# A change to a kernel

A Trainium2 kernel in raw Bass. Each change is traced through the code before it is run; then its result is given, and at the end why.

## The inputs

The reference program's inputs, by name, type and shape:

~~~text
L0_attn_x3d: float32 [16, 256, 128]
L0_attn_nu_log: float32 [32]
L0_attn_theta_log: float32 [32]
L0_attn_B_re: float32 [32, 128]
L0_attn_B_im: float32 [32, 128]
L0_attn_C_re: float32 [128, 32]
L0_attn_C_im: float32 [128, 32]
L0_attn_D_mat: float32 [128, 128]
L0_attn_W1: float32 [128, 512]
L0_attn_W2: float32 [512, 128]
L0_attn_res_logit: float32 []
L0_ffn_Wg: float32 [128, 8]
L0_ffn_W1: float32 [8, 128, 512]
L0_ffn_b1: float32 [8, 512]
L0_ffn_W2: float32 [8, 512, 128]
L0_ffn_b2: float32 [8, 128]
~~~

## The kernel

This version passes the check below. Parts that the changes do not touch are left out, as marked.

~~~python
from contextlib import ExitStack
import concourse.bass as bass
from concourse import mybir
P = 128
F32 = mybir.dt.float32
F32R = mybir.dt.float32r
U32 = mybir.dt.uint32
I32 = mybir.dt.int32
ALU = mybir.AluOpType
ACT = mybir.ActivationFunctionType
AX_X = mybir.AxisListType.X
D = 128
NS = 32
H = 512
HB = H // P
E = 8
CHUNK = 512
QT = CHUNK // P
ROW = D + 2
EPS = 1e-5
ROUND = 1.5 * 2.0**23
# ... lines 22 to 32 stand in the diff
    if isinstance(value, int) and value <= 0:
        return
    eng.wait_ge(sem, value)
def build(nc, x, nu_log, theta_log, B_re, B_im, C_re, C_im, D_mat, W1, W2, res_logit,
          Wg, FW1, fb1, FW2, fb2, out):
    NSEQ, S, _ = x.shape
    T = NSEQ * S
    NCH = T // CHUNK
    NT = T // P
    assert sum(PARTS) == NCH
    tiles = [QT * n for n in PARTS]
    slots = [(2 * n * P + E * (SLOTS - 1)) // SLOTS for n in tiles]
    tile0 = [0, tiles[0]]
    slot0 = [0, slots[0]]
    MT = sum(slots)
    MMAX = max(slots)
    NTP = max(tiles)
    starts = [0, PARTS[0]]
# ... lines 51 to 53 left out
    with ctx:
        def sb(name, shape, dt=F32):
            return ctx.enter_context(nc.sbuf_tensor(name, shape, dt))
        def sem(name):
            return ctx.enter_context(nc.semaphore(name))
# ... lines 59 to 61 left out
        XT_PS, BU_PS, Y_PS, Z_PS, R_PS, LG_PS = bank[0], bank[1], bank[2], bank[5], bank[6], bank[7]
        H_PS = [bank[3], bank[4]]
        XTB_PS, ZB_PS, YB_PS = bank[0], [bank[1], bank[2]], [bank[5], bank[6]]
        ident = sb("ident", [P, P])
        ones = sb("ones", [P, P])
        before = sb("before", [P, P])
        rev = sb("rev", [P, E])
        tok = sb("tok", [P, NT])
        dump = sb("dump", [P, MT * SQ])
        jio = sb("jio", [P, MMAX])
        restart = sb("restart", [P, E * NTP])
        zeros = sb("zeros", [P, 4 * ROW])
# ... lines 74 to 80 left out
        exps = sb("exps", [P, 4])
        negnu = sb("negnu", [P, 1])
        decay = sb("decay", [P, 1])
        om = sb("om", [P, 1])
# ... lines 85 to 91 stand in the diff
        tin = sb("tin", [P, S])
        rdec = sb("rdec", [P, 2, S])
        sgl = sb("sgl", [P, 4])
        ball, dm = early[:, 0:P], early[:, P:2 * P]
        cc = early[:, 2 * P:4 * P].rearrange("p (a n) -> p a n", a=2)
        cre, cim = early[:, 4 * P:4 * P + NS], early[:, 4 * P + NS:4 * P + 2 * NS]
# ... lines 98 to 104 left out
        fst = late[:, 2 * CHUNK:4 * CHUNK].rearrange("p (a h) -> p a h", a=2)
# ... lines 106 to 108 left out
        work = sb("work", [P, max(YO * SLOTS, 11 * CHUNK)])
        pt, ut, qc, qs = (work[:, n * CHUNK:(n + 1) * CHUNK] for n in range(4))
        xr = work[:, 4 * CHUNK:6 * CHUNK].rearrange("p (k q d) -> p k q d", k=2, q=QT)
        xt32 = work[:, 6 * CHUNK:9 * CHUNK].rearrange("p (k n) -> p k n", k=3)
        aw_st = work[:, 9 * CHUNK:11 * CHUNK].rearrange("p (a h) -> p a h", a=2)
        yo = work[:, 0:YO * SLOTS].rearrange("p (m q d) -> p m q d", m=YO, q=SQ)
# ... lines 115 to 123 left out
        rstd = sb("rstd", [P, NT])
        nmr = sb("nmr", [P, QT])
        rows = sb("rows", [P, 2, NT, ROW])
        bst = rows[0:E, 0].rearrange("p t r -> p (t r)")[:, 0:H + D]
        lg = sb("lg", [P, NT, E])
        m12 = sb("m12", [P, 2, NTP])
        s12 = sb("s12", [P, 2, NTP])
        n = NTP * E
        oh = late[:, 0:2 * n].rearrange("p (k t e) -> p k t e", k=2, e=E)
        lg2, dst = (late[:, i * n:(i + 1) * n].rearrange("p (t e) -> p t e", e=E) for i in (2, 3))
        hits, incl = (late[:, i * n:(i + 1) * n] for i in (4, 5))
        eq, sc = (early[:, i * n:(i + 1) * n].rearrange("p (t e) -> p t e", e=E) for i in range(2))
        dk = sb("dk", [P, 2, NTP])
        slot_i = sb("slot_i", [P, 2, NT], U32)
        xin, xex = (early[:, 2 * n + i * NTP * (E + 1):2 * n + (i + 1) * NTP * (E + 1)] for i in range(2))
        den = sb("den", [P, NTP])
        rden = sb("rden", [P, NTP])
        cnt = sb("cnt", [P, 8, E])
        at = 2 * n + 2 * NTP * (E + 1)
        cmp = early[:, at:at + MMAX * E].rearrange("p (m e) -> p m e", e=E)
        ej = sb("ej", [P, MMAX])
        ej7 = sb("ej7", [P, MMAX])
# ... lines 146 to 152 stand in the diff
        wslot = sb("wslot", [P, MT * SQ])
        dest = sb("dest", [P, MT * SQ], U32)
        sent = rows[:, 1].rearrange("p t r -> p (t r)")
        def y01(c):
            place, at = (sent, c) if c < PARTS[0] else (work, c - PARTS[0])
            return place[:, 2 * at * CHUNK:2 * (at + 1) * CHUNK].rearrange("p (a n) -> p a n", a=2)
        r3, res = (late[:, n * 2 * CHUNK:(n + 1) * 2 * CHUNK].rearrange("p (k q d) -> p k q d", k=2, q=QT) for n in range(2))
        f_st6 = early[:, 0:12 * QT].rearrange("p (k q n) -> p k q n", k=2, q=QT)
        f_mv = early[:, 12 * QT:16 * QT].rearrange("p (k q n) -> p k q n", k=2, q=QT)
        f_var, f_nmean, f_rstd, f_nmr = (early[:, n * QT:(n + 2) * QT].rearrange("p (k q) -> p k q", k=2) for n in range(16, 24, 2))
        SUM_PS = ZB_PS
        names = """zero_ready const_ready par_loaded b_loaded aw_loaded
            exps_ready negnu_ready decay_ready om_ready gam_ready dve_link pool_link ones_ready sig_exp cs_ready
            tables_ready ball_ready cc_ready setup_t setup_sb w_ready wgm_ready wgc_ready fw_hi fw_lo
            xT_ready xt_sb x_hi x_lo bu_ready p_ready u_ready q_ready y_ready y_hi y_lo
            pre_a h_act hh_ready hl_ready z_ready r_ready st_ready mv_ready ve_ready rstd_ready nmr_ready
            rt_ready row0_ready row1_ready lg_ready lg_sb
            hits_ready rank_ready rank_sb xin_ready xex_ready route_ready
            dispatched0 dispatched1 prefilled bias_loaded biasT_ready fbias_ready
            xTb_ready meta_ready w1use_ready w2use_ready xb_hi xb_lo preb_ready gelu_b hbh_ready hbh1_ready hbl_ready
            zb_ready yt_ready yT_ready yo_ready returned0 returned1
            f_sum f_r f_st f_mv f_ve f_rstd f_nmr f_res""".split()
        sm = {n: sem(n) for n in names}
        xr_loaded = [sem(f"xr_loaded{i}") for i in range(2)]
        fst_loaded = [sem(f"fst_loaded{i}") for i in range(2)]
        xb_loaded = [sem(f"xb_loaded{i}") for i in range(2)]
        y01_loaded = [sem(f"y01_loaded{i}") for i in range(NCH)]
        stored = [sem(f"stored{i}") for i in range(2)]
        NFW = 2 * E
        def fw_src(n):
            return FW1[n] if n < E else FW2[n - E].rearrange("(c p) d -> p c d", p=P)
        def fw_stage(n):
            return fst[:, n % 2, :]
# ... lines 186 to 194 left out
        def _(sp):
            def over_states(src):
                return bass.AP(tensor=src.tensor, offset=0, ap=[[0, 4], [1, NS], [1, 1]])
            sp.dma_start(logs[:, 0:1], over_states(theta_log)).then_inc(sm["par_loaded"], 16)
            sp.dma_start(logs[:, 1:2], over_states(nu_log)).then_inc(sm["par_loaded"], 16)
            sp.dma_start(logs[:, 2:3], bass.AP(tensor=res_logit.tensor, offset=0, ap=[[0, P], [1, 1]])).then_inc(sm["par_loaded"], 16)
            for k in range(4):
                sp.dma_start(ball[k * NS:(k + 1) * NS, :], B_re if k in (0, 3) else B_im).then_inc(sm["b_loaded"], 16)
            sp.dma_start(xr[:, 0], x_t[0]).then_inc(xr_loaded[0], 16)
            sp.dma_start(cre[:], C_re).then_inc(sm["b_loaded"], 16)
            sp.dma_start(cim[:], C_im).then_inc(sm["b_loaded"], 16)
            sp.dma_start(dm[:], D_mat).then_inc(sm["b_loaded"], 16)
            sp.dma_start(xr[:, 1], x_t[1]).then_inc(xr_loaded[1], 16)
            sp.dma_start(aw_st[:, 0, :], W1).then_inc(sm["aw_loaded"], 16)
            sp.dma_start(aw_st[:, 1, :].rearrange("p (c d) -> p c d", c=HB),
                         W2.rearrange("(c p) d -> p c d", p=P)).then_inc(sm["aw_loaded"], 16)
            sp.dma_start(wg[:], Wg).then_inc(sm["bias_loaded"], 16)
            sp.dma_start(bst[:, 0:H], fb1).then_inc(sm["bias_loaded"], 16)
            sp.dma_start(bst[:, H:H + D], fb2).then_inc(sm["bias_loaded"], 16)
            def weights(n):
                wait(sp, sm["fw_lo"], n - 1)
                sp.dma_start(fw_stage_in(n), fw_src(n)).then_inc(fst_loaded[n % 2], 16)
            for n in range(2):
                weights(n)
            blocks = MT * SQ // 4
            sp.wait_ge(sm["zero_ready"], 1)
            padding = slots_d.rearrange("(p a b) r -> p a (b r)", p=P, b=4)
            def x_load(c):
                sp.wait_ge(sm["xT_ready"], c - 1)
                sp.dma_start(xr[:, c % 2], x_t[c]).then_inc(xr_loaded[c % 2], 16)
            x_load(2)
            x_load(3)
            for c in range(NCH):
                if c < PADS:
# ... lines 229 to 235 stand in the diff
            sp.wait_ge(sm["fw_lo"], NFW)
            def load(g, k):
                wait(sp, sm["xTb_ready"], g - 1)
                wait(sp, sm["meta_ready"], g - 1)
                sp.dma_start(xb[:, k], slots_d[bass.ds(g * SLOTS, SLOTS), :].rearrange("(q p) r -> p q r", p=P)).then_inc(xb_loaded[k], 16)
            def loads(a, b):
# ... lines 242 to 244 left out
                with sp.Fori(0, (b - a) // 2) as i:
                    for k in range(2):
                        load(2 * i + (a + k), (a + k) % 2)
            sp.wait_ge(sm["dispatched0"], 16 * 2 * tiles[0])
            load(0, 0)
            load(1, 1)
            loads(2, slot0[1])
            sp.wait_ge(sm["dispatched1"], 16 * 2 * tiles[1])
            loads(slot0[1], MT)
            def results(c):
                src = results_d[0:2 * T, :].rearrange("(a c q p) d -> c a p q d", a=2, q=QT, p=P)[c]
                for a in range(2):
                    sp.dma_start(y01(c)[:, a].rearrange("p (q d) -> p q d", q=QT), src[a]).then_inc(y01_loaded[c], 16)
            sp.wait_ge(sm["returned0"], 16 * SQ * slots[0])
            for c in range(PARTS[0]):
                results(c)
            sp.wait_ge(sm["returned1"], 16 * SQ * slots[1])
            for c in range(PARTS[0], NCH):
                results(c)
            for c in range(NCH):
                sp.wait_ge(sm["f_res"], c + 1)
                sp.dma_start(out_t[c], res[:, c % 2]).then_inc(stored[c % 2], 16)
            for k in range(2):
                sp.wait_ge(stored[k], 16 * (NCH // 2))
            sp.wait_ge(sm["prefilled"], 16 * PADS)
        @block.gpsimd
        def _(pool):
# ... lines 272 to 276 left out
            pool.iota(steps[:], [[1, S]], base=0, channel_multiplier=0, allow_small_or_imprecise_dtypes=True).then_inc(sm["const_ready"], 1)
# ... lines 278 to 281 left out
            pool.tensor_tensor(negnu[:], exps[:, 1:2], minus[:, 0:1], ALU.mult).then_inc(sm["negnu_ready"], 1)
# ... lines 283 to 288 left out
            pool.tensor_tensor(exps[:, 2:3], logs[:, 2:3], minus[:, 0:1], ALU.mult).then_inc(sm["pool_link"], 1)
# ... lines 290 to 293 left out
            pool.memset(restart[:], 1.0).then_inc(sm["pool_link"], 1)
# ... lines 295 to 299 left out
            pool.iota(rev[:], [[-1, E]], base=E, channel_multiplier=0, allow_small_or_imprecise_dtypes=True)
            pool.iota(tok[:], [[P, NT]], base=0, channel_multiplier=1, allow_small_or_imprecise_dtypes=True)
            pool.iota(dump[:], [[P, MT * SQ]], base=2 * T, channel_multiplier=1, allow_small_or_imprecise_dtypes=True)
            pool.iota(jio[:], [[1, MMAX]], base=0, channel_multiplier=0, allow_small_or_imprecise_dtypes=True)
            pool.memset(restart[:, :].rearrange("p (e t) -> p e t", e=E)[:, :, 0:1], 0.0).then_inc(sm["const_ready"], 1)
            def weights(n):
# ... lines 306 to 308 left out
                pool.tensor_tensor(fw_dst(n, 1), fw_stage(n), fw_dst(n, 0).bitcast(F32), ALU.subtract).then_inc(sm["fw_lo"], 1)
            def norm(c):
                pool.wait_ge(sm["mv_ready"], QT * (c + 1))
                wait(pool, sm["row0_ready"], c)
                pool.tensor_tensor(var_e[:], mv[:, :, 1], epss[:, 0:4], ALU.add).then_inc(sm["ve_ready"], 1)
                pool.tensor_tensor(nmean[:], mv[:, :, 0], minus[:], ALU.mult)
                pool.wait_ge(sm["ve_ready"], c + 1)
                pool.tensor_tensor(rstd[:, QT * c:QT * (c + 1)], var_e[:], mhalves[:], ALU.pow).then_inc(sm["rstd_ready"], 1)
                pool.wait_ge(sm["rstd_ready"], c + 1)
                pool.tensor_tensor(nmr[:], nmean[:], rstd[:, QT * c:QT * (c + 1)], ALU.mult).then_inc(sm["nmr_ready"], 1)
            def dispatch(p, i):
                for k in range(2):
                    pool.indirect_dma_start(out=slots_d, out_offset=bass.IndirectOffsetOnAxis(ap=slot_i[:, k, i:i + 1], axis=0),
                                            in_=rows[:, k, i, :], in_offset=None).then_inc(sm[f"dispatched{p}"], 16)
            def send_back(p, j):
                g = slot0[p] + j
                pool.wait_ge(sm["yo_ready"], g + 1)
# ... lines 326 to 344 stand in the diff
            pool.wait_ge(sm["route_ready"], 2)
            pool.wait_ge(sm["row1_ready"], NCH)
            for i in range(tile0[1], NT):
                dispatch(1, i)
            for p in range(2):
                for j in range(slots[p]):
                    send_back(p, j)
            def final_norm(c, k):
                pool.wait_ge(sm["f_mv"], QT * c + QT)
                wait(pool, sm["f_res"], c - 1)
                pool.tensor_tensor(f_var[:, k], f_mv[:, k, :, 1], epss[:, 4:8], ALU.add).then_inc(sm["f_ve"], 1)
                pool.tensor_tensor(f_nmean[:, k], f_mv[:, k, :, 0], minus[:], ALU.mult)
                pool.wait_ge(sm["f_ve"], c + 1)
                pool.tensor_tensor(f_rstd[:, k], f_var[:, k], mhalves[:], ALU.pow).then_inc(sm["f_rstd"], 1)
                pool.wait_ge(sm["f_rstd"], c + 1)
                pool.tensor_tensor(f_nmr[:, k], f_nmean[:, k], f_rstd[:, k], ALU.mult).then_inc(sm["f_nmr"], 1)
            for c in range(NCH):
                final_norm(c, c % 2)
        @block.scalar
        def _(act):
# ... lines 365 to 368 left out
            def rows_of(c):
                act.wait_ge(sm["nmr_ready"], c + 1)
                for q in range(QT):
                    i = QT * c + q
                    last = act.activation(rows[:, 0, i, 0:D], R_PS[:, q * D:(q + 1) * D], ACT.Identity, bias=nmr[:, q:q + 1], scale=rstd[:, i:i + 1])
                last.then_inc(sm["row0_ready"], 1)
                act.wait_ge(sm["row0_ready"], c + 1)
                act.copy(rows[:, 1, QT * c:QT * (c + 1), 0:D], rows[:, 0, QT * c:QT * (c + 1), 0:D]).then_inc(sm["row1_ready"], 1)
# ... lines 377 to 380 left out
            def x_high(g, k):
                act.wait_ge(sm["xTb_ready"], g + 1)
                wait(act, sm["preb_ready"], HB * (g - 1))
                act.copy(xbt_h[k], XTB_PS[:, 0:SLOTS]).then_inc(sm["xb_hi"], 1)
# ... lines 385 to 401 left out
            def softmax_exp(p):
                act.wait_ge(sm["xin_ready"], p + 1)
                n = tiles[p] * (E + 1)
                act.activation(xex[:, 0:n], xin[:, 0:n], ACT.Exp).then_inc(sm["xex_ready"], 1)
# ... lines 406 to 423 left out
            def evacuate(g, k):
                act.wait_ge(sm["zb_ready"], HB * (g + 1))
                wait(act, sm["yT_ready"], g)
                act.activation(yt[:, 0:SLOTS], ZB_PS[k][:, 0:SLOTS], ACT.Identity,
                               bias=buse[:, k, HB:HB + 1]).then_inc(sm["yt_ready"], 1)
            def step(g, k, now, prev, nxt, far):
                if prev and not now:
                    evacuate(g - 1, 1 - k)
                if now:
                    act.wait_ge(sm["w2use_ready"], g + 1)
                    for b in range(HB):
                        act.wait_ge(sm["preb_ready"], HB * g + (b + 1))
                        wait(act, sm["hbl_ready"], HB * g + (b - 1))
                        act.activation(h32[:, b % 2, 0:SLOTS], H_PS[b % 2][:, 0:SLOTS], ACT.Gelu,
                                       bias=buse[:, k, b:b + 1]).then_inc(sm["gelu_b"], 1)
                        if b % 2 == 0:
                            act.wait_ge(sm["gelu_b"], HB * g + (b + 1))
                            wait(act, sm["zb_ready"], HB * g + (b + 1 - HB))
                            act.copy(ht_h[b], h32[:, b % 2, 0:SLOTS]).then_inc(sm["hbh_ready"], 1)
# ... lines 443 to 446 left out
                if prev:
                    act.wait_ge(sm["yT_ready"], g)
                    act.wait_ge(sm["meta_ready"], g)
                    for q in range(SQ):
                        i = (g - 1) * SQ + q
                        w = wslot[:, i:i + 1] if isinstance(i, int) else wslot[:, bass.ds(i, 1)]
                        last = act.activation(row_of_yo(g - 1, q), YB_PS[1 - k][:, q * D:(q + 1) * D], ACT.Copy, scale=w)
                    last.then_inc(sm["yo_ready"], 1)
            def row_of_yo(g, q):
                if isinstance(g, int):
                    return yo[:, g % YO, q, :]
                return yo[:, bass.ds(g % YO, 1), q, :].rearrange("p a d -> p (a d)")
# ... lines 459 to 469 stand in the diff
                wait(act, stored[k], 8 * (c - k))
                for q in range(QT):
                    last = act.activation(res[:, k, q, :], r3[:, k, q, :], ACT.Identity, bias=f_nmr[:, k, q:q + 1], scale=f_rstd[:, k, q:q + 1])
                last.then_inc(sm["f_res"], 1)
            for c in range(NCH):
                final_apply(c, c % 2)
        @block.vector
        def _(dve):
            chain = [0]
            def link(ins):
                chain[0] += 1
                ins.then_inc(sm["dve_link"], 1)
                dve.wait_ge(sm["dve_link"], chain[0])
            dve.wait_ge(sm["exps_ready"], 1)
            link(dve.tensor_scalar(turn[:, 0:1], exps[:, 0:1], 0.15915494309189535, None, ALU.mult))
            link(dve.tensor_scalar(turn[:, 1:2], turn[:, 0:1], ROUND, -ROUND, ALU.add, ALU.add))
            link(dve.tensor_tensor(turn[:, 0:1], turn[:, 0:1], turn[:, 1:2], ALU.subtract))
            link(dve.tensor_scalar(turn[:, 2:3], turn[:, 0:1], ROUND15, -ROUND15, ALU.add, ALU.add))
            link(dve.tensor_tensor(turn[:, 3:4], turn[:, 0:1], turn[:, 2:3], ALU.subtract))
            dve.wait_ge(sm["decay_ready"], 1)
            link(dve.tensor_tensor(om[:], decay[:], decay[:], ALU.mult))
            dve.tensor_scalar(om[:], om[:], -1.0, 1.0, ALU.mult, ALU.add).then_inc(sm["om_ready"], 1)
            dve.wait_ge(sm["const_ready"], 1)
            link(dve.tensor_scalar(ph[:, 0, :], steps[:], turn[:, 2:3], None, ALU.mult))
# ... lines 494 to 498 left out
            dve.tensor_tensor(ph[:, :, :], ph2[:, :, :], cs[:, :, :], ALU.subtract).then_inc(sm["tables_ready"], 1)
# ... lines 500 to 506 left out
            dve.tensor_tensor(dt_l[:], Z_PS[:, P:2 * P], dt_h[:].bitcast(F32), ALU.subtract).then_inc(sm["setup_sb"], 1)
# ... lines 508 to 511 left out
            dve.tensor_tensor(w2_l, aw_st[:, 1, :], w2_h.bitcast(F32), ALU.subtract).then_inc(sm["w_ready"], 1)
# ... lines 513 to 525 left out
            def x_split(c):
# ... lines 527 to 530 left out
                dve.tensor_tensor(xt_l[:, c % 2, :], xt32[:, c % 3, :], xt_h[:, c % 2, :].bitcast(F32), ALU.subtract).then_inc(sm["x_lo"], 1)
            def turn_in(c):
                dve.wait_ge(sm["bu_ready"], c + 1)
                dve.tensor_tensor(two(pt), two(BU_PS[:, :]), both(tin[:, :]), ALU.mult).then_inc(sm["p_ready"], 1)
                dve.wait_ge(sm["p_ready"], c + 1)
                dve.tensor_tensor_scan(ut, rdec[:, :, :].rearrange("p a s -> p (a s)"), pt, 0.0, ALU.mult, ALU.add).then_inc(sm["u_ready"], 1)
            def turn_back(c, n):
                dve.wait_ge(sm["u_ready"], c + 1)
                wait(dve, sm["y_ready"], c)
                dve.tensor_tensor(two((qc, qs)[n]), two(ut), both(cs[:, n, :]), ALU.mult).then_inc(sm["q_ready"], 1)
            def hidden_low(c, b):
                dve.wait_ge(sm["hh_ready"], HB * c + b + 1)
                dve.tensor_tensor(h_l[:, b, :], h32[:, b % 2, :], h_h[:, b, :].bitcast(F32), ALU.subtract).then_inc(sm["hl_ready"], 1)
            def stats(c):
                dve.wait_ge(sm["rt_ready"], c + 1)
                for q in range(QT):
                    dve.bn_stats(st6[:, q, :], R_PS[:, q * D:(q + 1) * D]).then_inc(sm["st_ready"], 1)
# ... lines 548 to 552 left out
            def logits(c):
                dve.wait_ge(sm["lg_ready"], c + 1)
                dve.tensor_copy(lg[:, QT * c:QT * (c + 1), :].rearrange("p q e -> p (q e)"), LG_PS[:, 0:QT * E]).then_inc(sm["lg_sb"], 1)
            def y_low(c):
                dve.wait_ge(sm["y_hi"], c + 1)
                dve.tensor_tensor(y_l[:], Y_PS[:], y_h[:].bitcast(F32), ALU.subtract).then_inc(sm["y_lo"], 1)
# ... lines 559 to 564 stand in the diff
                hidden_low(c, 1)
                if c + 2 < NCH:
                    x_split(c + 2)
                hidden_low(c, 2)
# ... lines 569 to 574 stand in the diff
                    y_low(c + 1)
                dve.wait_ge(sm["z_ready"], HB * (c + 1))
                wait(dve, sm["rt_ready"], c)
                dve.scalar_tensor_tensor(out=rt[:], in0=Z_PS[:], scalar=sgl[:, 2:3], in1=xt32[:, c % 3, :],
                                         op0=ALU.mult, op1=ALU.add).then_inc(sm["r_ready"], 1)
                if c == NCH - 1:
                    meta(0, 0)
                    x_low(0, 0)
# ... lines 583 to 618 stand in the diff
                link(dve.tensor_scalar(cnt[:, 1, :], cnt[:, 7, :], 1.0 / SLOTS, (SLOTS - 1) / 2 / SLOTS, ALU.mult, ALU.add))
                link(dve.tensor_scalar(cnt[:, 2, :], cnt[:, 1, :], ROUND, -ROUND, ALU.add, ALU.add))
# ... lines 621 to 646 stand in the diff
            turn_back(0, 1)
            x_split(1)
            dve.wait_ge(sm["wgm_ready"], 1)
            dve.scalar_tensor_tensor(out=wgc[:], in0=LG_PS[:, 0:E], scalar=-1.0 / D, in1=wg[:], op0=ALU.mult, op1=ALU.add).then_inc(sm["wgc_ready"], 1)
# ... lines 651 to 655 left out
            def experts_of(g, n):
                at = expert[0:1, g:g + n] if isinstance(g, int) else expert[0:1, bass.ds(g, n)]
                return nc.values_load_multi_w_load_instructions(at, engines=[mybir.EngineType.DVE], min_val=0, max_val=E - 1)[1]
# ... lines 659 to 664 left out
            def weights2(g, k, e):
                wait(dve, sm["zb_ready"], HB * (g - 1))
                part_of_weights(k, e, 1)
                wait(dve, sm["yt_ready"], g - 1)
                dve.tensor_copy(buse[:, k, :], fbias[:, bass.ds(e, 1), :].rearrange("p a b -> p (a b)")).then_inc(sm["w2use_ready"], 1)
            def meta(g, k):
# ... lines 671 to 673 left out
                dve.tensor_tensor(cut(dest), xb[:, k, :, D], cut(dump), ALU.add)
                dve.tensor_copy(cut(wslot), xb[:, k, :, D + 1]).then_inc(sm["meta_ready"], 1)
            def x_low(g, k):
                dve.wait_ge(sm["xb_hi"], g + 1)
                dve.tensor_tensor(xbt_l[k], XTB_PS[:, 0:SLOTS], xbt_h[k].bitcast(F32), ALU.subtract).then_inc(sm["xb_lo"], 1)
            def step(g, k, now, prev, nxt, far):
                if now:
                    for b in range(HB):
                        if b % 2:
                            dve.wait_ge(sm["gelu_b"], HB * g + (b + 1))
                            wait(dve, sm["zb_ready"], HB * g + (b + 1 - HB))
                            dve.tensor_copy(ht_h[b], h32[:, b % 2, 0:SLOTS]).then_inc(sm["hbh1_ready"], 1)
# ... lines 686 to 688 left out
                        dve.tensor_tensor(ht_l[b], h32[:, b % 2, 0:SLOTS], ht_h[b].bitcast(F32), ALU.subtract).then_inc(sm["hbl_ready"], 1)
# ... lines 690 to 692 left out
                            x_low(g + 1, 1 - k)
                            weights2(g + 1, 1 - k, e[0])
                            meta(g + 1, 1 - k)
                        if b == 3 and far:
# ... lines 697 to 705 stand in the diff
            weights1(1, 1, e[1])
            def last_stats():
# ... lines 708 to 714 stand in the diff
                x1 = rows[:, 0, QT * c:QT * (c + 1), 0:D]
                dve.tensor_tensor(r3[:, k], SUM_PS[k][:, :].rearrange("p (q d) -> p q d", q=QT), x1, ALU.add).then_inc(sm["f_r"], 1)
                dve.wait_ge(sm["f_r"], c + 1)
                for q in range(QT):
# ... lines 719 to 723 left out
            for c in range(NCH):
                final(c, c % 2)
        @block.tensor
        def _(pe):
# ... lines 728 to 735 left out
            def products(out_, wh, wl, xh, xl, start, stop):
# ... lines 737 to 739 left out
            def x_transposed(c):
                pe.wait_ge(xr_loaded[c % 2], 16 * (c // 2 + 1))
                wait(pe, sm["xt_sb"], c)
                for q in range(QT):
                    last = pe.transpose(XT_PS[:, q * P:(q + 1) * P], xr[:, c % 2, q, :], ident[:])
                last.then_inc(sm["xT_ready"], 1)
# ... lines 746 to 749 left out
            def logits(c):
                pe.wait_ge(sm["r_ready"], c + 1)
                wait(pe, sm["lg_sb"], c)
                if c == PARTS[0] + 1:
                    pe.wait_ge(sm["rank_sb"], 1)
                for q in range(QT):
                    last = mm(LG_PS[:, q * E:(q + 1) * E], rt[:, q * P:(q + 1) * P], wgc[:], start=True, stop=True)
                last.then_inc(sm["lg_ready"], 1)
            def r_transposed(c):
                wait(pe, sm["row0_ready"], c)
                for q in range(QT):
                    last = pe.transpose(R_PS[:, q * D:(q + 1) * D], rt[:, q * P:(q + 1) * P], ident[:])
                last.then_inc(sm["rt_ready"], 1)
# ... lines 763 to 768 left out
            def chunk(c):
                pe.wait_ge(sm["y_lo"], c + 1)
                for b in range(HB):
                    wait(pe, sm["h_act"], HB * c + b - 1)
                    products(H_PS[b % 2][:], w1_h[:, b * P:(b + 1) * P], w1_l[:, b * P:(b + 1) * P], y_h[:], y_l[:],
# ... lines 774 to 779 stand in the diff
                    if b == 2 and c >= 1:
                        logits(c - 1)
                if c + 1 < NCH:
                    outputs(c + 1)
                wait(pe, sm["r_ready"], c)
                for b in range(HB):
                    if b == 2 and c + 2 < NCH:
                        inputs(c + 2)
                    if b == 3 and c == NCH - 1:
# ... lines 789 to 792 left out
                    products(Z_PS[:], w2_h[:, b * D:(b + 1) * D], w2_l[:, b * D:(b + 1) * D], h_h[:, b, :], h_l[:, b, :],
                             b == 0, b == HB - 1).then_inc(sm["z_ready"], 1)
            def ranks(p):
                pe.wait_ge(sm["const_ready"], 4)
                pe.wait_ge(sm["hits_ready"], p + 1)
                mm(LG_PS[:, 0:E], before[:], cnt[:, 0, :], start=True, stop=True)
                mm(LG_PS[:, E:2 * E], ones[:], cnt[:, 0, :], start=True, stop=True).then_inc(sm["rank_ready"], 1)
# ... lines 800 to 806 left out
            for b in range(HB + 1):
                last = pe.transpose(H_PS[0][:, b * E:(b + 1) * E], bst[:, b * P:(b + 1) * P], ident[0:E, 0:E])
            last.then_inc(sm["biasT_ready"], 1)
# ... lines 810 to 814 left out
            def xt(g, k):
                wait_loaded(pe, g, k)
                wait(pe, sm["xb_lo"], g)
                for q in range(SQ):
                    last = pe.transpose(XTB_PS[:, q * P:(q + 1) * P], xb[:, k, q, 0:D], ident[:])
                last.then_inc(sm["xTb_ready"], 1)
            def hidden(g, k, b):
                wait(pe, sm["gelu_b"], HB * g + (b - 1))
                products(H_PS[b % 2][:, 0:SLOTS], wuse[k][:, 0, b * P:(b + 1) * P], wuse[k][:, 1, b * P:(b + 1) * P],
                         xbt_h[k], xbt_l[k], True, True).then_inc(sm["preb_ready"], 1)
            def step(g, k, now, prev, nxt, far):
# ... lines 826 to 828 left out
                if prev:
                    pe.wait_ge(sm["yt_ready"], g)
                    wait(pe, sm["yo_ready"], g - 2)
                    for q in range(SQ):
                        last = pe.transpose(YB_PS[1 - k][:, q * D:(q + 1) * D], yt[:, q * P:(q + 1) * P], ident[:])
                    last.then_inc(sm["yT_ready"], 1)
                if now:
                    pe.wait_ge(sm["w2use_ready"], g + 1)
                    for b in range(HB):
# ... lines 838 to 840 left out
                            hidden(g + 1, 1 - k, 0)
                            hidden(g + 1, 1 - k, 1)
                        if b == 3 and far:
                            xt(g + 2, k)
# ... lines 845 to 853 stand in the diff
            pe.wait_ge(sm["xb_lo"], 1)
            hidden(0, 0, 0)
            hidden(0, 0, 1)
            xt(1, 1)
# ... lines 858 to 864 stand in the diff
                mm(SUM_PS[k][:], ident[:], y01(c)[:, 0], start=True, stop=False)
                mm(SUM_PS[k][:], ident[:], y01(c)[:, 1], start=False, stop=True).then_inc(sm["f_sum"], 1)
            for c in range(NCH):
                final_sum(c, c % 2)
def walk(eng, M, step, cuts):
    def one(g):
# ... lines 871 to 877 stand in the diff
    for a, b in zip(at, at[1:]):
        if a in cuts:
            cuts[a]()
        if b - a >= 2:
            with eng.Fori(0, (b - a) // 2) as i:
                for k in range(2):
                    step(2 * i + (a + k), (a + k) % 2, True, True, True, True)
        if (b - a) % 2:
            step(b - 1, (b - 1) % 2, True, True, True, True)
    one(M - 2)
    one(M - 1)
    one(M)
# ... lines 890 to 911 left out
~~~

## The check

Each version is built for the chip and then run in the instruction-level simulator with its race detector on. The run must end, and the outputs must be finite and agree with the reference within bounds. A version can fail by a data race, a semaphore race, a deadlock, NaN or inf, wrong values, a read of memory that it has not written, or a refusal by the build. The simulator fills memory that was never written with NaN and refuses most reads of bytes that still belong to an earlier tile. The race detector takes semaphore waits and drains, with what follows from them, as order. Queue order serves between TensorE's matmuls and transposes, except in the row-tile case below; on another engine it does not order a compute instruction's write after an earlier compute instruction's read, whatever the distance. It also counts as data races, when nothing orders them, two engines on one PSUM bank and 32-partition quadrant, reads included; two matmuls from different row tiles of one tiling mode into one bank and quadrant; and two Pool instructions in which different Q7 cores both read or both write the same 16 partitions, the cores being counted from each operand's start partition. A wait on an engine's compute instruction covers its earlier compute instructions. Most reads of SBUF or PSUM bytes last written under another tensor's name are refused, padding included.

## Change 1, to the kernel above

~~~diff
--- before.py
+++ after.py
@@ -22,11 +22,11 @@
 ROUND15 = 1.5 * 2.0**8
 TWO_PI = 6.283185
 BIG = 3.0e38
-PARTS = (3, 5)
+PARTS = (2, 6)
 SQ = 3
 SLOTS = SQ * P
 ROUTE1 = 2
-PIECES = 4
+PIECES = (0, 6, 10, 13, 16)
 PADS = 6
 YO = 21
 def wait(eng, sem, value):
@@ -85,7 +85,7 @@
         gam = sb("gam", [P, 1])
         turn = sb("turn", [P, 4])
         late = sb("late", [P, 4 * CHUNK])
-        early = sb("early", [P, 4 * P + 2 * NS + S + 2 * E])
+        early = sb("early", [P, max(4 * P + 2 * NS + S, 2 * NTP * (2 * E + 1) + MMAX * E)])
         steps = early[:, 4 * P + 2 * NS:4 * P + 2 * NS + S]
         ph, ph2 = (late[:, n * CHUNK:(n + 1) * CHUNK].rearrange("p (a s) -> p a s", a=2) for n in range(2))
         cs = sb("cs", [P, 2, S])
@@ -146,7 +146,7 @@
         expert = sb("expert", [P, MT], I32)
         ht_h = [h_h[:, b, 0:SLOTS] for b in range(HB)]
         ht_l = [h_l[:, b, 0:SLOTS] for b in range(HB)]
-        xb = late[:, 2 * CHUNK:2 * CHUNK + 2 * SQ * ROW].rearrange("p (k q r) -> p k q r", k=2, q=SQ)
+        xb = late[:, 4 * CHUNK - 2 * SQ * ROW:].rearrange("p (k q r) -> p k q r", k=2, q=SQ)
         xbt_h = [xt_h[:, k, 0:SLOTS] for k in range(2)]
         xbt_l = [xt_l[:, k, 0:SLOTS] for k in range(2)]
         yt = rt
@@ -229,7 +229,7 @@
                     a, b = blocks * c // PADS, blocks * (c + 1) // PADS
                     sp.dma_start(padding[:, a:b], zeros[:, :].rearrange("p (a n) -> p a n", a=1).to_broadcast([P, b - a, 4 * ROW])
                                  ).then_inc(sm["prefilled"], 16)
-                for n in range(min(PIECES * c + 2, NFW), min(PIECES * (c + 1) + 2, NFW)):
+                for n in range(*(min(m + 2, NFW) for m in PIECES[c:c + 2]) if c + 1 < len(PIECES) else (0,)):
                     weights(n)
                 if c + 4 < NCH:
                     x_load(c + 4)
@@ -326,19 +326,19 @@
                 for q in range(SQ):
                     pool.indirect_dma_start(out=results_d, out_offset=bass.IndirectOffsetOnAxis(ap=dest[:, SQ * g + q:SQ * g + q + 1], axis=0),
                                             in_=yo[:, g % YO, q, :], in_offset=None).then_inc(sm[f"returned{p}"], 16)
-            routed = PARTS[0] + 1
+            routed = PARTS[0] + 2
             first = 0
             for c in range(NCH + 2):
                 if c >= 2:
                     norm(c - 2)
-                for n in range(min(PIECES * c, NFW), min(PIECES * (c + 1), NFW)):
+                for n in range(*PIECES[c:c + 2] if c + 1 < len(PIECES) else (0,)):
                     weights(n)
                 if c > routed:
                     if c == routed + 1:
                         pool.wait_ge(sm["prefilled"], 16 * PADS)
                         pool.wait_ge(sm["route_ready"], 1)
                         pool.wait_ge(sm["row1_ready"], PARTS[0])
-                    last = tiles[0] * (c - routed) // (NCH - 1 - routed) if c < NCH - 1 else tiles[0]
+                    last = min(tiles[0] * (c - routed) // 2, tiles[0])
                     for i in range(first, last):
                         dispatch(0, i)
                     first = last
@@ -459,11 +459,10 @@
             def rows_before_last():
                 rows_of(NCH - 2)
                 act.wait_ge(sm["rt_ready"], NCH)
-            def last_rows():
-                rows_of(NCH - 1)
+            def second_exp():
                 softmax_exp(1)
                 act.preload_act_table_set("gelu_and_others")
-            walk(act, MT, step, {1: rows_before_last, ROUTE1: last_rows,
+            walk(act, MT, step, {1: rows_before_last, ROUTE1: lambda: rows_of(NCH - 1), ROUTE1 + 2: second_exp,
                                  YO + 1: lambda: act.wait_ge(sm["returned0"], 16 * SQ * slots[0])})
             def final_apply(c, k):
                 act.wait_ge(sm["f_nmr"], c + 1)
@@ -559,6 +558,8 @@
             def chunk(c):
                 if c + 1 < NCH:
                     turn_back(c + 1, 0)
+                if c == PARTS[0] + 2:
+                    route_ranks(0)
                 hidden_low(c, 0)
                 if c + 1 < NCH:
                     turn_back(c + 1, 1)
@@ -569,6 +570,12 @@
                 if c >= 1:
                     logits(c - 1)
                 hidden_low(c, 3)
+                if c == PARTS[0]:
+                    route_choice(0, 0)
+                if c == PARTS[0] + 1:
+                    route_hits(0)
+                if c == PARTS[0] + 2:
+                    route_slots(0)
                 if c + 2 < NCH:
                     turn_in(c + 2)
                 if c + 1 < NCH:
@@ -583,36 +590,44 @@
                 if c >= 1:
                     stats(c - 1)
                     aggregate(c - 1)
-            def route(p):
-                n, t0, M, g0 = tiles[p], tile0[p], slots[p], slot0[p]
+                if c == PARTS[0]:
+                    route_choice(0, 1)
+                if c == PARTS[0] + 2:
+                    route_weights(0)
+            def over_e(t, n):
+                return t.rearrange("p (n a) -> p n a", a=1).to_broadcast([P, n, E])
+            def route_choice(p, k):
+                n, t0 = tiles[p], tile0[p]
                 lgp = lg[:, t0:t0 + n, :]
-                dve.wait_ge(sm["lg_sb"], starts[p] + PARTS[p])
+                if k == 0:
+                    dve.wait_ge(sm["lg_sb"], starts[p] + PARTS[p])
+                    src = lgp
+                else:
+                    src = lg2[:, 0:n, :]
+                    link(dve.scalar_tensor_tensor(out=src, in0=oh[:, 0, 0:n, :], scalar=-BIG, in1=lgp, op0=ALU.mult, op1=ALU.add))
+                link(dve.tensor_reduce(m12[:, k, 0:n], src, AX_X, ALU.max))
+                link(dve.tensor_tensor(eq[:, 0:n, :], src, over_e(m12[:, k, 0:n], n), ALU.is_equal))
+                link(dve.tensor_tensor(sc[:, 0:n, :], eq[:, 0:n, :], rev[:, :].rearrange("p (a e) -> p a e", a=1).to_broadcast([P, n, E]), ALU.mult))
+                link(dve.tensor_reduce(s12[:, k, 0:n], sc[:, 0:n, :], AX_X, ALU.max))
+                link(dve.tensor_tensor(oh[:, k, 0:n, :], sc[:, 0:n, :], over_e(s12[:, k, 0:n], n), ALU.is_equal))
+            def route_hits(p):
+                n, t0 = tiles[p], tile0[p]
+                hv, iv = hits[:, 0:E * n], incl[:, 0:E * n]
+                link(dve.tensor_tensor(hv.rearrange("p (e t) -> p t e", e=E), oh[:, 0, 0:n, :], oh[:, 1, 0:n, :], ALU.add))
+                rs = restart[:]
+                if n != NTP:
+                    rs = cmp[:, :, :].rearrange("p a b -> p (a b)")[:, 0:E * n]
+                    link(dve.tensor_copy(rs.rearrange("p (e t) -> p e t", e=E), restart[:, :].rearrange("p (e t) -> p e t", e=E)[:, :, 0:n]))
+                xl = xin[:, 0:n * E].rearrange("p (n e) -> p n e", e=E)
+                x2 = xin[:, n * E:n * (E + 1)]
+                link(dve.tensor_tensor_scan(iv, rs, hv, 0.0, ALU.mult, ALU.add))
+                dve.tensor_copy(cnt[:, 0, :], iv.rearrange("p (e t) -> p e t", e=E)[:, :, n - 1]).then_inc(sm["hits_ready"], 1)
+                dve.tensor_tensor(xl, lg[:, t0:t0 + n, :], over_e(m12[:, 0, 0:n], n), ALU.subtract)
+                link(dve.tensor_tensor(x2, m12[:, 1, 0:n], m12[:, 0, 0:n], ALU.subtract))
                 dve.wait_ge(sm["rstd_ready"], starts[p] + PARTS[p])
-                def over_e(t):
-                    return t.rearrange("p (n a) -> p n a", a=1).to_broadcast([P, n, E])
-                link(dve.tensor_tensor(lgp, lgp, over_e(rstd[:, t0:t0 + n]), ALU.mult))
-                for k in range(2):
-                    src = lgp if k == 0 else lg2[:, 0:n, :]
-                    link(dve.tensor_reduce(m12[:, k, 0:n], src, AX_X, ALU.max))
-                    link(dve.tensor_tensor(eq[:, 0:n, :], src, over_e(m12[:, k, 0:n]), ALU.is_equal))
-                    link(dve.tensor_tensor(sc[:, 0:n, :], eq[:, 0:n, :], rev[:, :].rearrange("p (a e) -> p a e", a=1).to_broadcast([P, n, E]), ALU.mult))
-                    link(dve.tensor_reduce(s12[:, k, 0:n], sc[:, 0:n, :], AX_X, ALU.max))
-                    link(dve.tensor_tensor(oh[:, k, 0:n, :], sc[:, 0:n, :], over_e(s12[:, k, 0:n]), ALU.is_equal))
-                    if k == 0:
-                        link(dve.scalar_tensor_tensor(out=lg2[:, 0:n, :], in0=oh[:, 0, 0:n, :], scalar=-BIG, in1=lgp, op0=ALU.mult, op1=ALU.add))
-                hv = hits[:, 0:E * n]
-                iv = incl[:, 0:E * n]
-                link(dve.tensor_tensor(hv.rearrange("p (e t) -> p t e", e=E), oh[:, 0, 0:n, :], oh[:, 1, 0:n, :], ALU.add))
-                if n != NTP:
-                    rs = restart[:, :].rearrange("p (e t) -> p e t", e=E)[:, :, 0:n]
-                    link(dve.tensor_copy(cmp[:, :, :].rearrange("p a b -> p (a b)")[:, 0:E * n].rearrange("p (e t) -> p e t", e=E), rs))
-                    rsv = cmp[:, :, :].rearrange("p a b -> p (a b)")[:, 0:E * n]
-                else:
-                    rsv = restart[:]
-                link(dve.tensor_tensor_scan(iv, rsv, hv, 0.0, ALU.mult, ALU.add))
-                dve.tensor_copy(cnt[:, 0, :], iv.rearrange("p (e t) -> p e t", e=E)[:, :, n - 1]).then_inc(sm["hits_ready"], 1)
-                dve.tensor_tensor(xin[:, 0:n * E].rearrange("p (n e) -> p n e", e=E), lgp, over_e(m12[:, 0, 0:n]), ALU.subtract)
-                dve.tensor_tensor(xin[:, n * E:n * (E + 1)], m12[:, 1, 0:n], m12[:, 0, 0:n], ALU.subtract).then_inc(sm["xin_ready"], 1)
+                dve.tensor_tensor(xl, xl, over_e(rstd[:, t0:t0 + n], n), ALU.mult)
+                dve.tensor_tensor(x2, x2, rstd[:, t0:t0 + n], ALU.mult).then_inc(sm["xin_ready"], 1)
+            def route_ranks(p):
                 dve.wait_ge(sm["rank_ready"], p + 1)
                 dve.tensor_copy(cnt[:, 6:8, :].rearrange("p a e -> p (a e)"), LG_PS[:, 0:2 * E]).then_inc(sm["rank_sb"], 1)
                 dve.wait_ge(sm["rank_sb"], p + 1)
@@ -621,26 +636,33 @@
                 link(dve.tensor_tensor_scan(cnt[:, 3, :], ones[:, 0:E], cnt[:, 2, :], 0.0, ALU.mult, ALU.add))
                 link(dve.tensor_tensor(cnt[:, 4, :], cnt[:, 3, :], cnt[:, 2, :], ALU.subtract))
                 link(dve.scalar_tensor_tensor(out=cnt[:, 5, :], in0=cnt[:, 4, :], scalar=float(SLOTS), in1=cnt[:, 6, :], op0=ALU.mult, op1=ALU.add))
-                link(dve.tensor_tensor(dst[:, 0:n, :], iv.rearrange("p (e t) -> p t e", e=E),
+            def route_slots(p):
+                n, t0 = tiles[p], tile0[p]
+                off = slot0[p] * SLOTS - 1
+                link(dve.tensor_tensor(dst[:, 0:n, :], incl[:, 0:E * n].rearrange("p (e t) -> p t e", e=E),
                                        cnt[:, 5:6, :].to_broadcast([P, n, E]), ALU.add))
-                off = g0 * SLOTS - 1
+                dve.tensor_tensor(eq[:, 0:n, :], oh[:, 0, 0:n, :], dst[:, 0:n, :], ALU.mult)
+                link(dve.tensor_tensor(sc[:, 0:n, :], oh[:, 1, 0:n, :], dst[:, 0:n, :], ALU.mult))
+                dve.tensor_reduce(dk[:, 0, 0:n], eq[:, 0:n, :], AX_X, ALU.add)
+                link(dve.tensor_reduce(dk[:, 1, 0:n], sc[:, 0:n, :], AX_X, ALU.add))
+                dve.tensor_scalar(slot_i[:, :, t0:t0 + n], dk[:, :, 0:n], float(off), None, ALU.add)
                 for k in range(2):
-                    link(dve.tensor_tensor(sc[:, 0:n, :], oh[:, k, 0:n, :], dst[:, 0:n, :], ALU.mult))
-                    link(dve.tensor_reduce(dk[:, k, 0:n], sc[:, 0:n, :], AX_X, ALU.add))
-                    dve.tensor_scalar(slot_i[:, k, t0:t0 + n], dk[:, k, 0:n], float(off), None, ALU.add)
-                    link(dve.scalar_tensor_tensor(out=s12[:, k, 0:n], in0=dk[:, k, 0:n], scalar=-1.0, in1=tok[:, t0:t0 + n], op0=ALU.mult, op1=ALU.add))
+                    ins = dve.scalar_tensor_tensor(out=s12[:, k, 0:n], in0=dk[:, k, 0:n], scalar=-1.0, in1=tok[:, t0:t0 + n], op0=ALU.mult, op1=ALU.add)
+                link(ins)
+                for k in range(2):
                     dve.tensor_scalar(rows[:, k, t0:t0 + n, D], s12[:, k, 0:n], float(k * T - 2 * T - off), None, ALU.add)
+            def route_weights(p):
+                n, t0, M, g0 = tiles[p], tile0[p], slots[p], slot0[p]
                 dve.wait_ge(sm["xex_ready"], p + 1)
-                link(dve.tensor_reduce(den[:, 0:n], xex[:, 0:n * E].rearrange("p (n e) -> p n e", e=E), AX_X, ALU.add))
-                link(dve.reciprocal(rden[:, 0:n], den[:, 0:n]))
-                dve.tensor_copy(rows[:, 0, t0:t0 + n, D + 1], rden[:, 0:n])
-                link(dve.tensor_tensor(rows[:, 1, t0:t0 + n, D + 1], xex[:, n * E:n * (E + 1)], rden[:, 0:n], ALU.mult))
+                dve.tensor_reduce(den[:, 0:n], xex[:, 0:n * E].rearrange("p (n e) -> p n e", e=E), AX_X, ALU.add)
                 link(dve.tensor_tensor(cmp[:, 0:M, :], jio[:, 0:M].rearrange("p (m a) -> p m a", a=1).to_broadcast([P, M, E]),
                                        cnt[:, 3:4, :].to_broadcast([P, M, E]), ALU.is_ge))
+                dve.reciprocal(rden[:, 0:n], den[:, 0:n])
                 link(dve.tensor_reduce(ej[:, 0:M], cmp[:, 0:M, :], AX_X, ALU.add))
+                dve.tensor_copy(rows[:, 0, t0:t0 + n, D + 1], rden[:, 0:n])
+                dve.tensor_tensor(rows[:, 1, t0:t0 + n, D + 1], xex[:, n * E:n * (E + 1)], rden[:, 0:n], ALU.mult)
                 link(dve.tensor_scalar(ej7[:, 0:M], ej[:, 0:M], float(E - 1), None, ALU.min))
                 dve.tensor_copy(expert[:, g0:g0 + M], ej7[:, 0:M]).then_inc(sm["route_ready"], 1)
-                dve.wait_ge(sm["route_ready"], p + 1)
             x_split(0)
             turn_in(0)
             turn_back(0, 0)
@@ -697,9 +719,9 @@
                             weights1(g + 2, k, e[1])
             for c in range(NCH):
                 chunk(c)
-                if c == PARTS[0] + 1:
-                    route(0)
+                if c == NCH - 2:
                     dve.wait_ge(sm["fw_lo"], NFW)
+                    dve.wait_ge(sm["route_ready"], 1)
                     e = experts_of(0, 2)
                     weights1(0, 0, e[0])
                     weights2(0, 0, e[0])
@@ -708,7 +730,17 @@
                 stats(NCH - 1)
                 logits(NCH - 1)
                 aggregate(NCH - 1)
-            walk(dve, MT, step, {1: last_stats, ROUTE1: lambda: route(1)})
+            def second_choices():
+                route_choice(1, 0)
+                route_choice(1, 1)
+            def second_slots():
+                route_ranks(1)
+                route_slots(1)
+            def second_weights():
+                route_weights(1)
+                dve.wait_ge(sm["route_ready"], 2)
+            walk(dve, MT, step, {1: last_stats, ROUTE1: second_choices, ROUTE1 + 1: lambda: route_hits(1),
+                                 ROUTE1 + 2: second_slots, ROUTE1 + 3: second_weights})
             def final(c, k):
                 dve.wait_ge(sm["f_sum"], c + 1)
                 wait(dve, sm["f_res"], c - 1)
@@ -774,6 +806,7 @@
                              True, True).then_inc(sm["pre_a"], 1)
                     if b == 1:
                         if c == PARTS[0] + 2:
+                            pe.wait_ge(sm["lg_sb"], c - 1)
                             ranks(0)
                         if c + 2 < NCH:
                             x_transposed(c + 2)
@@ -845,9 +878,6 @@
                         pe.wait_ge(sm["hbl_ready"], HB * g + (b + 1))
                         products(ZB_PS[k][:, 0:SLOTS], wuse[k][:, 2, b * D:(b + 1) * D], wuse[k][:, 3, b * D:(b + 1) * D],
                                  ht_h[b], ht_l[b], b == 0, b == HB - 1).then_inc(sm["zb_ready"], 1)
-            def last_ranks():
-                pe.wait_ge(sm["row0_ready"], NCH)
-                ranks(1)
             for c in range(NCH):
                 chunk(c)
             pe.wait_ge(sm["w1use_ready"], 1)
@@ -858,7 +888,8 @@
             def last_logits():
                 logits(NCH - 1)
                 r_transposed(NCH - 1)
-            walk(pe, MT, step, {1: last_logits, ROUTE1: last_ranks})
+            walk(pe, MT, step, {1: last_logits, ROUTE1: lambda: pe.wait_ge(sm["row0_ready"], NCH),
+                                ROUTE1 + 2: lambda: ranks(1)})
             def final_sum(c, k):
                 pe.wait_ge(y01_loaded[c], 32)
                 wait(pe, sm["f_r"], c - 1)
@@ -871,7 +902,7 @@
         if g in cuts:
             cuts[g]()
         step(g, g % 2, g < M, g >= 1, g + 1 < M, g + 2 < M)
-    first = 3
+    first = ROUTE1 + 3
     at = [first] + sorted(g for g in cuts if g >= first) + [M - 2]
     for g in range(first):
         one(g)
~~~

### Trace

1. Diff, in order.
- Constants: PARTS (2,6) gives tiles [8,24], tile0 [0,8], slots (2048+3064)//384=13 and (6144+3064)//384=23, MT=36, MMAX=23, NTP=24, slot0 [0,13]. PIECES becomes a tuple of cut points.
- `early` resized. `xb` moved to the end of `late`.
- SP and Pool: weight ranges taken from PIECES. Pool: `routed`=4 and new dispatch limits.
- ACT: cuts at 1, 2, 4 and 22.
- DVE: `route` split into choice, hits, ranks, slots and weights, placed in chunks 2 to 4. For part 1 they sit in walk cuts 2, 3, 4 and 5.
- PE: an `lg_sb` wait before `ranks(0)`. Part 1: `row0_ready` wait at cut 2, `ranks(1)` at cut 4.
- `walk`: `first = ROUTE1 + 3` = 5.

2. Does `early` hold everything? eq and sc take 2*192=384 columns, xin and xex run from 384 to 816, cmp takes 23*8=184 up to 1000. The new size is max(832, 816+184)=1000. It fits exactly. The part 0 use of cmp as `rs` needs 64 columns. The setup data also in `early` is read before the chunks as far as printed, though some setup lines are left out.

3. Does `late` collide? n=192: oh 0:384, lg2 384:576, dst 576:768, hits 768:960, incl 960:1152. `fst` starts at 1024. Part 0 uses incl[:, 0:64], columns 960:1024, so it stays below the staging area during the chunks. Part 1 uses up to 1152, at cut 3, after DVE's `fw_lo` wait for NFW in chunk 6. `xb` starts at 2048-780=1268, above 1152. `xb` loads follow `sp.wait_ge(sm["fw_lo"], NFW)`. No overlap is live.

4. Can the weight pipeline stall? Pool takes 0..5, 6..9, 10..12, 13..15 at c=0..3. SP issues 2..7, 8..11, 12..14, 15. SP's weight n needs fw_lo n-1: weight 7 needs 6 (given at Pool c=0), weight 11 needs 10 (c=1), weight 14 needs 13 (c=2), weight 15 needs 14 (c=3). x_load(4) to x_load(7) need transposes of PE chunks 0 to 3. Pool's norm(1) at c=3 precedes its weights, so `rstd_ready` 2 reaches DVE's `route_hits(0)` in chunk 3. No cycle in what is printed.

5. Does `ranks(0)` share LG_PS safely? In PE chunk 4, b==1 waits `lg_sb` 3, which is logits(2), copied in DVE chunk 3. Then ranks writes columns 0:16. logits(3) at b==2 waits `rank_sb` 1 through `c == PARTS[0] + 1`. DVE's route_ranks(0) stands before hidden_low(4,0), and PE at b==1 needs only h_act 16, all of chunk 3. No stall, no bank conflict. For part 1, `hits_ready` 2 covers DVE's last LG_PS copy.

6. Do the new unlinked DVE instructions race among themselves? In route_weights den is written unlinked, and the linked cmp instruction after it covers it before `dve.reciprocal`. rden is covered by the linked ej reduce before it is read. In route_slots eq is covered by the linked sc multiply, and the dk reduces by the second's link. s12 k=0 is covered by `link(ins)`. xl is covered by the link of x2. These hold.

7. Is `rev` ready when route_choice(0,0) runs in chunk 2? The old code reached it after a `rstd_ready` wait, which covered Pool's iotas. Now only `lg_sb` is waited there. A chain through ACT's rows_of(0) into `hh_ready`, or a const_ready wait in setup, could cover it; both are in left-out lines. This stays open and carries no verdict. restart is read one chunk later, after stats(1) waited rt_ready 2, whose transposes waited `row0_ready` 1 and so Pool's norm(0).

8. Values: choosing on logits not multiplied by rstd keeps the order, because rstd is positive, and xl and x2 are multiplied afterwards. In Pool, `last` is 4 at c=5 and 8 from c=6, so all eight part 0 tiles are dispatched once.

9. Now `walk`, run by hand for DVE with cuts {1, 2, 3, 4, 5}. `for g in range(first): one(g)` runs g=0..4; `one` calls the cuts 1 to 4 once each. Then `at = [first] + sorted(g for g in cuts if g >= first) + [M - 2]`. Cut 5 satisfies g >= 5, so at = [5, 5, 34]. The pairs are (5,5) and (5,34).
- Pair (5,5): `if a in cuts: cuts[a]()` calls second_weights. b-a=0, so no step runs.
- Pair (5,34): a=5 is in cuts again, so second_weights is emitted a second time, and then the Fori of 14 pairs and the one odd step.
For ACT, at = [5, 22, 34]; for PE, [5, 34]. Neither repeats. Before the change first was 3 with DVE cuts 1 and 2, so no cut equalled it.

10. What does the second emission do? The first ends with `dve.tensor_copy(expert[:, g0:g0 + M], ...)` raising route_ready to 2, and DVE waits for 2. The second passes `xex_ready` 2 at once, recomputes the same values, and raises route_ready to 3. No hang follows: its wait for 2 is already met. The values are identical, because xex, cnt and jio are unchanged.

11. Who reads meanwhile? Pool: `pool.wait_ge(sm["route_ready"], 2)`, `row1_ready` 8, then dispatch(1, i) for i=8..31, each an indirect DMA with `in_=rows[:, k, i, :]`, 130 columns including D+1. These start once the first call's increment lands. The second call writes `rows[:, 0, t0:t0 + n, D + 1]` and `rows[:, 1, t0:t0 + n, D + 1]`, the same words of tiles 8 to 31. Does any DVE wait between order these writes after the DMAs? The second call's waits are `xex_ready` and its own links, and nothing waits on dispatched1 before it. The reverse order would need Pool to wait for route_ready 3; it waits for 2. So the DMA reads and the second write are unordered. The Trainium skill, on the DMA engines, gives the completion semaphore as the ordering for a DMA, and DVE takes no wait on it here. Equal values do not remove a race to a detector that goes by order.

12. Weighing: the repeated cut follows from printed lines on every schedule, and it leaves DVE writes of the `rows` weight column unordered with Pool's dispatch DMAs. The open question on `rev` would also be a data race if it failed. Spaces, counts and waits otherwise closed. The forecast is a data race on `rows`, reported at the second emission of route_weights(1).

Verdict before the run: it fails with a data race (chance of passing: 6 in 100).

### Result

The version failed with a data race.

~~~text
RaceCondition: Single-core race (core 0)
WRITE(rows) without proper synchronization with prior op READ(rows) that updates dispatched1 to 16, but this WRITE only waited on dispatched1 >= 0. The prior op is SDMA packets on SWDGE queue 0 (qPoolDynamic) engines 0,1,2,3,4,5,6,7,8,9,10,11,12,13,14,15 (#16 on engine 0).
Prior Instruction I-449 :  PL DMACopy out=[dt.float32@slots_d_set:[[130, 13824], [1, 130]]] in=[dt.float32@rows_set+1040:[[8320, 128], [1, 130]], dt.uint32@slot_i_set+8:[[64, 128], [1, 1]], R[Pool_last_index_447]] queue=qPoolDynamic mode=Copy oob_is_err=True cce_op=AluOpType.bypass single_packet=False ant_dge_precooked=False  update:S[dispatched1]+=16
Current Instruction I-2874 : DVE TensorCopy wait:S[dve_link]>=76 out=[dt.float32@rows_set+1169:[[8320, 128], [130, 24]]] in=[dt.float32@rden_set:[[24, 128], [1, 24]]] 
~~~

## Trying a fix

Steps 9 to 11 found it: I-2874 is the second `route_weights(1)`, I-449 tile 8's dispatch (1040 = 8*130). `walk` must call cut 5 once. Separately, MT = 36 makes groups 34 and 35 reuse `yo` slots 13 and 14, whose reads count in unawaited `returned1`.

~~~diff
--- before.py
+++ after.py
@@ -46,4 +46,5 @@
     slot0 = [0, slots[0]]
     MT = sum(slots)
+    back0 = max(slots[0], MT - YO)
     MMAX = max(slots)
     NTP = max(tiles)
@@ -256,8 +257,8 @@
                 for a in range(2):
                     sp.dma_start(y01(c)[:, a].rearrange("p (q d) -> p q d", q=QT), src[a]).then_inc(y01_loaded[c], 16)
-            sp.wait_ge(sm["returned0"], 16 * SQ * slots[0])
+            sp.wait_ge(sm["returned0"], 16 * SQ * back0)
             for c in range(PARTS[0]):
                 results(c)
-            sp.wait_ge(sm["returned1"], 16 * SQ * slots[1])
+            sp.wait_ge(sm["returned1"], 16 * SQ * (MT - back0))
             for c in range(PARTS[0], NCH):
                 results(c)
@@ -326,5 +327,5 @@
                 for q in range(SQ):
                     pool.indirect_dma_start(out=results_d, out_offset=bass.IndirectOffsetOnAxis(ap=dest[:, SQ * g + q:SQ * g + q + 1], axis=0),
-                                            in_=yo[:, g % YO, q, :], in_offset=None).then_inc(sm[f"returned{p}"], 16)
+                                            in_=yo[:, g % YO, q, :], in_offset=None).then_inc(sm["returned0" if g < back0 else "returned1"], 16)
             routed = PARTS[0] + 2
             first = 0
@@ -464,5 +465,5 @@
                 act.preload_act_table_set("gelu_and_others")
             walk(act, MT, step, {1: rows_before_last, ROUTE1: lambda: rows_of(NCH - 1), ROUTE1 + 2: second_exp,
-                                 YO + 1: lambda: act.wait_ge(sm["returned0"], 16 * SQ * slots[0])})
+                                 YO + 1: lambda: act.wait_ge(sm["returned0"], 16 * SQ * back0)})
             def final_apply(c, k):
                 act.wait_ge(sm["f_nmr"], c + 1)
@@ -904,5 +905,5 @@
         step(g, g % 2, g < M, g >= 1, g + 1 < M, g + 2 < M)
     first = ROUTE1 + 3
-    at = [first] + sorted(g for g in cuts if g >= first) + [M - 2]
+    at = [first] + sorted(g for g in cuts if g > first) + [M - 2]
     for g in range(first):
         one(g)
~~~

With `g > first`, DVE's `at` is [5, 34], and cut 5 runs once. `returned0` now counts groups 0 to 14, 720 in all, and ACT awaits that full count at step 22, before any reuse; `returned1` keeps 21 groups. Pool sends group 14 from step 15's output, so no cycle appears, and no space is added. The remaining risk is an ordering fault after the first stop, in steps that had not yet run or in left-out lines. Chance of passing: 80 in 100.

The patched version passed the check.

The run, in the simulator and not on a chip, confirms that the `walk` line and the `back0` lines pass together; neither part was run alone, so no run shows that the `back0` lines were needed. The patch cures the repeated call. SP and ACT now wait for groups 13 and 14 too, SP before part 0's results, which do not need them, and ACT at step 22, though slot 13 is first reused at step 35. "unawaited `returned1`" holds for ACT, which writes `yo`: SP waits for it before `results(c)` of part 1.

## Why change 1 failed

The deciding rule is that a write and a DMA's read of the same bytes must be ordered, here the write after the read; it comes from the message, and the Trainium skill's page on DMA likewise names the completion semaphore as the ordering. The kernel above was protected because `first` was 3 and DVE's cuts stood only at 1 and 2, so no boundary could repeat.

On a chip. By the code the second call recomputes identical words from unchanged `xex`, so the dispatched data should be unharmed (not run).

The trace in hindsight. The forecast of the trace was right. Step 9 decided it by running `walk` by hand; steps 10 and 11 carried it to the very pair in the message.

Step 12 is false in "Spaces, counts and waits otherwise closed": ACT's cut at `YO + 1` waits for 13 groups, while MT - YO = 36 - 21 = 15 groups of `yo` are overwritten. With PARTS (3, 5), `slots[0]` was 15 and MT - YO was also 36 - 21 = 15, so the wait covered exactly those groups. No run showed this second race. No printed line orders ACT's writes of groups 34 and 35 after the reads of groups 13 and 14; some ACT lines are left out. The patched version orders them.

Step 7 rested on left-out lines. Its doubt about `rev` is settled for the check: the patched version passed, with that read unchanged.

To carry over. When a change moves a loop's peeled start or adds a cut, write out the list of boundaries for each engine and look for a value that appears twice; when it alters a split, recount every wait sized by the old split against the buffer it protects.
